# A change to a kernel

A Trainium2 kernel in Tile for eight cores. Each change is traced through the code before it is run; then its result is given, and at the end why.

## The inputs

From the reference program:

~~~python
kernel_name = 'mk_xattn_seq_d2_seqx_r2_b4c051'
~~~

The reference program's inputs, by name, type and shape, before any split over the cores:

~~~text
x: bfloat16 [4, 1024, 512]
ctx_1024: bfloat16 [4, 64, 512]
L0_xattn_Wq_s: bfloat16 [16, 512, 32]
L0_xattn_bq_s: bfloat16 [16, 32]
L0_xattn_Wk_s: bfloat16 [16, 512, 32]
L0_xattn_bk_s: bfloat16 [16, 32]
L0_xattn_Wv_s: bfloat16 [16, 512, 32]
L0_xattn_bv_s: bfloat16 [16, 32]
L0_xattn_W1: bfloat16 [512, 512]
L0_xattn_b1: bfloat16 [512]
L0_xattn_g1: bfloat16 [512]
L0_xattn_be1: bfloat16 [512]
L0_xattn_Wq_c: bfloat16 [16, 512, 32]
L0_xattn_bq_c: bfloat16 [16, 32]
L0_xattn_Wk_c: bfloat16 [16, 512, 32]
L0_xattn_bk_c: bfloat16 [16, 32]
L0_xattn_Wv_c: bfloat16 [16, 512, 32]
L0_xattn_bv_c: bfloat16 [16, 32]
L0_xattn_W2: bfloat16 [512, 512]
L0_xattn_b2: bfloat16 [512]
L0_xattn_g2: bfloat16 [512]
L0_xattn_be2: bfloat16 [512]
L0_xattn_g3: bfloat16 [512]
L0_xattn_be3: bfloat16 [512]
L0_xattn_Wf1: bfloat16 [512, 2048]
L0_xattn_bf1: bfloat16 [2048]
L0_xattn_Wf2: bfloat16 [2048, 512]
L0_xattn_bf2: bfloat16 [512]
L1_xattn_Wt: bfloat16 [512, 512]
L1_xattn_bt: bfloat16 [512]
L1_xattn_Wv: bfloat16 [512, 512]
L1_xattn_bv: bfloat16 [512]
L1_xattn_Wg: bfloat16 [512, 1024]
L1_xattn_bg: bfloat16 [512]
L1_xattn_gamma: bfloat16 [512]
L1_xattn_beta: bfloat16 [512]
~~~

## The kernel

This version passes the check below.

~~~python
import numpy as np
import ml_dtypes
from concourse import mybir, bass
from concourse.libnrt import PhysicalAddress, get_dma_mask_from_physical, logical_to_physical_core_id
F = mybir.ActivationFunctionType
A = mybir.AluOpType
AX = mybir.AxisListType
BF = mybir.dt.bfloat16
F32 = mybir.dt.float32
SC = float(np.sqrt(32.0))
def input_shard_spec():
    b = (("core_a", "core_b"), None, None)
    return {"x": b, "ctx_1024": b}
def phys_of(arm, rank):
    return logical_to_physical_core_id(arm.logical - arm.logical % 8 + rank, arm.node_id_4, trn_type="TRN2")
def xfer(arm, rank, src, dst, sem, n):
    m = get_dma_mask_from_physical(arm.pa.phys, phys_of(arm, rank))
    es = [e for e in range(16) if m >> e & 1][:n]
    assert len(es) == n
    pa = PhysicalAddress.from_phys(phys_of(arm, rank))
    return bass.RemoteDMATransfer(dma_engine_mask=sum(1 << e for e in es), srcs=[src],
                                  dsts=[bass.Dst(dst, rid=pa.rid, pnc=pa.pnc, write_sem=sem)])
def const_arrays():
    i128 = np.eye(128)
    mask = np.zeros((2, 128, 64))
    for c in range(2):
        for k in range(64):
            mask[c, k, k:] = 1
            mask[c, 64 + k, min(64, k + 1 - c):] = 1
    E = np.zeros((128, 4, 32))
    SEL = np.zeros((128, 4, 128))
    EC = np.zeros((128, 8, 128))
    for g in range(4):
        E[:, g, g] = 1
        for r in range(4):
            SEL[32 * r + g, g, 32 * r:32 * r + 32] = 1
            hp, i = divmod(r, 2)
            EC[64 * i:64 * i + 64, 2 * g + hp, 32 * r + g] = 1
            if g == 0:
                EC[64 * i:64 * i + 64, hp, 32 * r + 4:32 * r + 32] = 1
    E[:, 0, 4:] = 1
    c2 = np.concatenate([E.reshape(128, -1), SEL.reshape(128, -1), EC.reshape(128, -1)], 1)
    b = ml_dtypes.bfloat16
    return i128.astype(b), mask.astype(b), c2.astype(b)
def kernel(tc, ins, outs):
    nc = tc.nc
    out = outs[0]
    L0 = lambda n: ins["L0_xattn_" + n]
    L1 = lambda n: ins["L1_xattn_" + n]
    identd, maskd, c2d = [nc.inline_tensor(a, name=n) for a, n in zip(const_arrays(), ("identd", "maskd", "c2d"))]
    with tc.sbuf_pool(name="sb", bufs=1) as sb, tc.psum_pool(name="ps", bufs=1) as pp, \
            nc.allow_non_contiguous_dma("parameter columns"):
        KS = sb.tile([128, 2, 4, 512], BF, name="KS")
        Vb = sb.tile([128, 8, 512], BF, name="Vb")
        A8 = sb.tile([128, 8], F32, name="A8")
        every = sb.tile([128, 8, 4, 512], BF, name="every")
        shared = [KS[:, 1], Vb[64:128], A8[:, 4:8], every[:]]
        with tc.collective(replica_groups=[list(range(8))], shared_outs=shared, sems=7) as cc:
            body(tc, nc, ins, out, L0, L1, identd, maskd, c2d, sb, pp, KS, Vb, A8, every, cc)
def body(tc, nc, ins, out, L0, L1, identd, maskd, c2d, sb, pp, KS, Vb, A8, every, cc):
    V, S, T, G = nc.vector, nc.scalar, nc.tensor, nc.gpsimd
    dma = nc.sync.dma_start
    def st(shape, dt, name, tag=None, bufs=1):
        return sb.tile(shape, dt, name=name, tag=tag or name, bufs=bufs)
    def mmt(shape, dt=F32, tag="mm"):
        return pp.tile(shape, dt, name=tag, tag=tag, bufs=2)
    def mm(o, lhsT, rhs, start, stop):
        T.matmul(o, lhsT=lhsT, rhs=rhs, start=start, stop=stop, skip_group_check=True)
    def send_pair(src, dst, i, n=16):
        for arm in tc.SwitchCoreId([mybir.EngineType.Pool], n=128):
            r = arm.logical % 8
            cc.remote_dma_fused([xfer(arm, r ^ 1, src, dst, cc.sems[i].sem, n)])
        cc.wait_inc(cc.sems[i], n, acquire=[dst])
    S.preload_act_table_set("natural_log_exp_and_others")
    pid = nc.sync.partition_id()
    xt = st([128, 4, 512], BF, "xt")
    xsrc = ins["x"][0].rearrange("(t p two) c -> two p t c", p=128, two=2)[bass.ds(pid % 2, 1)].rearrange("o p t c -> p (o t) c")
    for t in range(4):
        dma(out=xt[:, t, :], in_=xsrc[:, t, :])
    ident = st([128, 128], BF, "ident")
    S.dma_start(out=ident[:], in_=identd[:, :])
    def col4(n, eng):
        a = st([128, 4], BF, n + "b")
        eng.dma_start(out=a[:], in_=L0(n).rearrange("(p j) -> p j", j=4))
        return a
    gb = {n: col4(n, S) for n in ("g1", "be1")}
    def wqkv(n, tag=None, eng=nc.sync):
        w = st([128, 16, 4, 32], BF, n, tag)
        eng.dma_start(out=w[:], in_=L0(n).rearrange("h (p j) d -> p h j d", j=4))
        return w
    def jhd(w, n, tag):
        o = st([128, 4, 512], BF, n, tag)
        for j in range(4):
            G.tensor_copy(o[:, j, :].rearrange("p (h d) -> p h d", d=32), w[:, :, j, :])
        return o
    Wk = jhd(wqkv("Wk_s", "wraw", S), "Wkt", "wA")
    Wv = wqkv("Wv_s", "wB")
    Wq = jhd(wqkv("Wq_s", "OT"), "Wqt", "wC")
    mask = st([128, 64], BF, "mask")
    dma(out=mask[:], in_=maskd[bass.ds(pid % 2, 1)].rearrange("o p c -> (o p) c"))
    NR = 40
    PR = st([NR, 128], BF, "PR")
    row = 0
    cidx = {}
    for n, src, k in (("bq_s", L0("bq_s").rearrange("h d -> (h d)"), 4), ("bq_c", L0("bq_c").rearrange("h d -> (h d)"), 4), ("bv_s", L0("bv_s").rearrange("h d -> (h d)"), 4),
                      ("bv_c", L0("bv_c").rearrange("h d -> (h d)"), 4), ("bf1", L0("bf1"), 16), ("bv", L1("bv"), 4), ("bt", L1("bt"), 4)):
        dma(out=PR[row:row + k, :], in_=src.rearrange("(g p) -> g p", p=128))
        cidx[n] = row
        row += k
    c2 = st([128, 128 + 512 + 1024], BF, "c2")
    dma(out=c2[:], in_=c2d[:, :])
    E_ = [c2[:, 32 * g:32 * g + 32] for g in range(4)]
    SEL = [c2[:, 128 + 128 * g:256 + 128 * g] for g in range(4)]
    EC = [c2[:, 640 + 128 * q:768 + 128 * q] for q in range(8)]
    for n in ("g2", "be2", "g3", "be3"):
        gb[n] = col4(n, nc.sync)
    ctx = st([64, 512], BF, "ctx")
    dma(out=ctx[:], in_=ins["ctx_1024"][0])
    Wkc = jhd(wqkv("Wk_c", "wraw"), "Wkct", "Wkct")
    Wvc = wqkv("Wv_c")
    def wfull(ap, n, k, tag=None):
        w = st([128, k, ap.shape[1]], BF, n, tag)
        dma(out=w[:], in_=ap.rearrange("(g p) n -> p g n", p=128))
        return w
    W1 = wfull(L0("W1"), "W1", 4)
    rows = st([1, 3, 512], BF, "rows")
    for i, ap in enumerate((L0("b1"), L0("b2"), L1("bg"))):
        dma(out=rows[:, i, :], in_=ap.rearrange("(o n) -> o n", o=1))
    Wt = wfull(L1("Wt"), "Wt", 4)
    Wg = wfull(L1("Wg"), "Wg", 4)
    Wf1 = st([128, 4, 2048], BF, "Wf1")
    dma(out=Wf1[:], in_=L0("Wf1").rearrange("(p j) n -> p j n", j=4))
    Wf2 = wfull(L0("Wf2"), "Wf2", 16)
    bcr = {}
    for n, ap in (("bf2", L0("bf2")), ("gamma", L1("gamma")), ("beta", L1("beta"))):
        bcr[n] = st([128, 512], BF, n + "_bc")
        dma(out=bcr[n][:], in_=ap[:].partition_broadcast(128))
    eps = st([128, 1], F32, "eps")
    V.memset(eps[:], 1e-5)
    mhalf = st([128, 1], F32, "mhalf")
    V.memset(mhalf[:], -0.5)
    one1 = st([1, 128], BF, "one1")
    V.memset(one1[:], 1.0)
    onef = st([128, 128], F32, "onef")
    G.memset(onef[:], 1.0)
    KcBD = st([128, 4, 2, 128], BF, "KcBD")
    VcBD = st([128, 4, 2, 128], BF, "VcBD")
    G.memset(KcBD[:], 0.0)
    G.memset(VcBD[:], 0.0)
    gf = {}
    for n in gb:
        gf[n] = st([128, 4], F32, n + "f")
    def stats(src):
        s6 = st([128, 6], F32, "s6", bufs=4)
        mv = st([128, 2], F32, "mv", bufs=6)
        V.bn_stats(s6[:], src)
        V.bn_aggr(mv[:], s6[:])
        return mv
    def rstd_act(mv):
        S.activation(mv[:, 1:2], mv[:, 1:2], F.Ln, bias=eps[:])
        S.activation(mv[:, 1:2], mv[:, 1:2], F.Exp, scale=-0.5)
    def ln_T(srcs, g, be, dst, evac):
        pT = mmt([128, 4, 256], BF)
        for i, src in enumerate(srcs):
            mv = stats(src)
            rstd_act(mv)
            xn = st([128, 512], BF, "xn", bufs=3)
            V.tensor_scalar(xn[:], src, mv[:, 0:1], mv[:, 1:2], op0=A.subtract, op1=A.mult)
            for j in range(4):
                T.transpose(pT[:, j, 128 * i:128 * i + 128], xn[:, j::4], ident[:])
        for j in range(4):
            if evac[j] == "v":
                V.tensor_scalar(dst[:, j, :], pT[:, j, :], g[:, j:j + 1], be[:, j:j + 1], op0=A.mult, op1=A.add)
            else:
                S.activation(dst[:, j, :], pT[:, j, :], F.Identity, scale=g[:, j:j + 1], bias=be[:, j:j + 1])
    for n in ("g1", "be1"):
        V.tensor_copy(gf[n][:], gb[n][:])
    xT1 = st([128, 4, 512], BF, "xT1")
    for h in range(2):
        ln_T([xt[:, 2 * h, :], xt[:, 2 * h + 1, :]], gf["g1"], gf["be1"], xT1[:, :, 256 * h:256 * h + 256], "vsvs")
    for g in range(4):
        ps = mmt([128, 512], tag="s")
        for j in range(4):
            mm(ps[:], Wk[:, j, 128 * g:128 * g + 128], xT1[:, j, :], j == 0, j == 3)
        (V.tensor_copy if g % 2 else S.copy)(KS[:, 0, g, :], ps[:])
    send_pair(KS[:, 0], KS[:, 1], 0)
    KT = st([128, 4, 8, 2, 64], BF, "KT")
    for sl in range(2):
        for g in range(4):
            V.tensor_copy(KT[:, g, :, sl, :], KS[:, sl, g, :].rearrange("p (k c) -> p k c", c=64))
    for t in range(4):
        ps = mmt([128, 512], tag="s")
        for j in range(4):
            mm(ps[:], xT1[:, j, 128 * t:128 * t + 128], Wv[:, :, j, :], j == 0, j == 3)
        V.tensor_copy(Vb[0:64, 2 * t, :], ps[0:64, :])
        S.copy(Vb[0:64, 2 * t + 1, :], ps[64:128, :])
    send_pair(Vb[0:64], Vb[64:128], 1)
    pcol = mmt([128, NR], BF)
    T.transpose(pcol[:], PR[:], ident[0:NR, 0:NR])
    cols = st([128, NR], F32, "cols")
    V.tensor_copy(cols[:], pcol[:])
    col = lambda n, k: cols[:, cidx[n] + k:cidx[n] + k + 1]
    QT = st([128, 4, 512], BF, "QT")
    for g in range(4):
        ps = mmt([128, 512], tag="s")
        for j in range(4):
            mm(ps[:], Wq[:, j, 128 * g:128 * g + 128], xT1[:, j, :], j == 0, j == 3)
        if g % 2:
            V.tensor_scalar(QT[:, g, :], ps[:], col("bq_s", g), None, op0=A.add)
        else:
            S.activation(QT[:, g, :], ps[:], F.Identity, bias=col("bq_s", g))
    OT = st([128, 4, 512], BF, "OT")
    def normalise(D, Ou, dst):
        Rf = st([128, 256], F32, "Rf")
        V.reciprocal(Rf[:], D)
        Rb = st([128, 256], BF, "Rb")
        V.tensor_copy(Rb[:], Rf[:])
        for gg in range(2):
            B = mmt([128, 2, 256])
            for k in range(2):
                mm(B[:, k, :], SEL[2 * gg + k], Rb[:], True, True)
            V.tensor_tensor(dst[:, 2 * gg:2 * gg + 2, :], Ou[:, 2 * gg:2 * gg + 2, :], B[:], op=A.mult)
    def attn(h):
        q0 = 256 * h
        units = [[0, 1, 3], [2]] if h == 0 else [[0, 1], [2, 3], [4, 5, 7], [6]]
        D = pp.tile([128, 256], F32, name="D", tag="D", bufs=1)
        Ou = st([128, 4, 256], BF, "Ou")
        for g in range(4):
            O = pp.tile([128, 256], F32, name="O", tag="O", bufs=1)
            for ui, u in enumerate(units):
                lay, off = [], 0
                for kb in u:
                    lo = max(q0, 64 * kb)
                    n = q0 + 256 - lo
                    lay.append((kb, lo, n, off))
                    off += n
                P = st([128, 4, 512], BF, "P", bufs=2)
                for hp in range(2):
                    Sp = pp.tile([128, 2, 512], F32, name="s", tag="s", bufs=2)
                    for kb, lo, n, of in lay:
                        for i in range(2):
                            r = 2 * hp + i
                            mm(Sp[:, i, of:of + n], KT[32 * r:32 * r + 32, g, kb].rearrange("p s c -> p (s c)"),
                               QT[32 * r:32 * r + 32, g, lo:lo + n], True, True)
                    S.activation(P[:, 2 * hp:2 * hp + 2, 0:off], Sp[:, :, 0:off], F.Exp, scale=SC)
                for kb, lo, n, of in lay:
                    if kb >= 4 * h:
                        G.tensor_tensor(P[:, :, of:of + 64], P[:, :, of:of + 64],
                                        mask[:].unsqueeze(1).to_broadcast([128, 4, 64]), op=A.mult)
                for kb, lo, n, of in lay:
                    first = kb == 0
                    last = ui == len(units) - 1 and kb == u[-1]
                    for r in range(4):
                        mm(O[32 * r:32 * r + 32, lo - q0:], Vb[:, kb, 128 * g + 32 * r:128 * g + 32 * r + 32],
                           P[:, r, of:of + n], first, last)
                    for r in range(4):
                        mm(D[32 * r:32 * r + 32, lo - q0:], E_[g], P[:, r, of:of + n], first and g == 0, last and g == 3)
            V.tensor_copy(Ou[:, g, :], O[:])
        normalise(D[:], Ou, OT[:, :, q0:q0 + 256])
    attn(0)
    ctxT = st([128, 4, 64], BF, "ctxT")
    pT = mmt([128, 4, 64], BF)
    for j in range(4):
        T.transpose(pT[:, j, :], ctx[:, j::4], ident[0:64, 0:64])
    V.tensor_copy(ctxT[:], pT[:])
    ps = mmt([128, 4, 64])
    for g in range(4):
        for j in range(4):
            mm(ps[:, g, :], Wkc[:, j, 128 * g:128 * g + 128], ctxT[:, j, :], j == 0, j == 3)
    for r in range(4):
        V.tensor_copy(KcBD[32 * r:32 * r + 32, :, r // 2, 64 * (r % 2):64 * (r % 2) + 64], ps[32 * r:32 * r + 32])
    ps = mmt([64, 4, 2, 2, 32])
    for j in range(4):
        mm(ps[:].rearrange("p a b c d -> p (a b c d)"), ctxT[:, j, :], Wvc[:, :, j, :], j == 0, j == 3)
    for hp in range(2):
        for i in range(2):
            V.tensor_copy(VcBD[64 * i:64 * i + 64, :, hp, 64 * hp + 32 * i:64 * hp + 32 * i + 32], ps[:, :, hp, i, :])
    W2 = wfull(L0("W2"), "W2", 4, "wA")
    Wqc = jhd(wqkv("Wq_c", "wraw"), "Wqct", "wB")
    for n in ("g2", "be2", "g3", "be3"):
        G.tensor_copy(gf[n][:], gb[n][:])
    colb = st([128, 12, 128], BF, "colb")
    for i, n in enumerate(("bv_s", "bv_c", "bt")):
        for g in range(4):
            G.tensor_scalar(colb[:, 4 * i + g, :], onef[:], col(n, g), None, op0=A.mult)
    bbc = st([128, 2, 512], F32, "bbc")
    for i, w in enumerate((W1, W2)):
        ps = mmt([128, 512])
        for g in range(4):
            mm(ps[:], colb[:, 4 * i + g, :], w[:, g, :], g == 0, False)
        mm(ps[:], one1[:], rows[:, i, :], False, True)
        V.tensor_copy(bbc[:, i, :], ps[:])
    R = st([128, 4, 512], F32, "R")
    for t in range(4):
        G.tensor_tensor(R[:, t, :], xt[:, t, :], bbc[:, 0, :], op=A.add)
    Wvl = wfull(L1("Wv"), "Wvl", 4, "wraw")
    s64 = st([64, 128], BF, "s64")
    G.memset(s64[:], 1.0 / 64)
    ps = mmt([128, 512])
    mm(ps[:], s64[:], ctx[:], True, True)
    pooled = st([128, 512], F32, "pooled", "cbc")
    V.tensor_copy(pooled[:], ps[:])
    vpc = st([128, 4], F32, "vpc")
    junk = st([128, 512], BF, "junk")
    for t in range(4):
        V.tensor_tensor_reduce(out=junk[:], in0=Wvl[:, t, :], in1=pooled[:], scale=1.0, scalar=0.0, op0=A.mult, op1=A.add,
                               accum_out=vpc[:, t:t + 1])
    V.tensor_tensor(vpc[:], vpc[:], cols[:, cidx["bv"]:cidx["bv"] + 4], op=A.add)
    def col_to_bc(c4, dst, scale):
        ps = mmt([128, 512])
        for t in range(4):
            dg = st([128, 128], F32, "dg", bufs=2)
            G.tensor_scalar(dg[:], ident[:], c4[:, t:t + 1], scale, op0=A.mult, op1=A.mult)
            mm(ps[:, 128 * t:128 * t + 128], onef[:], dg[:], True, True)
        V.tensor_copy(dst[:], ps[:])
    vph = st([128, 512], F32, "vph")
    col_to_bc(vpc, vph, 0.5)
    vpl = st([128, 4], F32, "vpl")
    vphi = st([128, 4], BF, "vphi")
    G.tensor_copy(vphi[:], vpc[:])
    G.tensor_tensor(vpl[:], vpc[:], vphi[:], op=A.subtract)
    vphf = st([128, 4], F32, "vphf")
    G.tensor_copy(vphf[:], vphi[:])
    vcb = st([128, 8, 128], BF, "vcb", "Ou")
    for t in range(4):
        G.tensor_scalar(vcb[:, t, :], onef[:], vphf[:, t:t + 1], None, op0=A.mult)
        G.tensor_scalar(vcb[:, 4 + t, :], onef[:], vpl[:, t:t + 1], None, op0=A.mult)
    ps = mmt([128, 512])
    for k in range(8):
        mm(ps[:], vcb[:, k, :], Wt[:, k % 4, :], k == 0, k == 7)
    u = st([128, 512], F32, "u")
    V.tensor_copy(u[:], ps[:])
    wc = st([128, 4], F32, "wc")
    for t in range(4):
        V.tensor_tensor_reduce(out=junk[:], in0=Wg[:, t, 512:1024], in1=vph[:], scale=1.0, scalar=0.0, op0=A.mult, op1=A.add,
                               accum_out=wc[:, t:t + 1])
    wbc = st([128, 512], F32, "wbc")
    col_to_bc(wc, wbc, 2.0)
    WgT = st([128, 4, 512], BF, "WgT", "Wv_c")
    for k in range(4):
        pT = mmt([128, 512], BF)
        for t in range(4):
            T.transpose(pT[:, 128 * t:128 * t + 128], Wg[:, t, 128 * k:128 * k + 128], ident[:])
        V.tensor_copy(WgT[:, k, :], pT[:])
    ps = mmt([128, 512])
    for k in range(4):
        mm(ps[:], colb[:, 8 + k, :], WgT[:, k, :], k == 0, False)
    mm(ps[:], one1[:], rows[:, 2, :], False, True)
    cbc = st([128, 512], F32, "cbc")
    V.tensor_copy(cbc[:], ps[:])
    MT = st([128, 4, 512], BF, "MT", "wC")
    for j in range(4):
        ps = mmt([128, 512])
        for k in range(4):
            mm(ps[:], Wt[:, k, j::4], WgT[:, k, :], k == 0, k == 3)
        V.tensor_copy(MT[:, j, :], ps[:])
    attn(1)
    zpre = st([128, 4, 512], F32, "zpre", "Wg")
    def post(h):
        tl = (2 * h, 2 * h + 1)
        ts = slice(256 * h, 256 * h + 256)
        for t in tl:
            ps = mmt([128, 512])
            for g in range(4):
                mm(ps[:], OT[:, g, 128 * t:128 * t + 128], W1[:, g, :], g == 0, g == 3)
            V.tensor_tensor(R[:, t, :], ps[:], R[:, t, :], op=A.add)
        xT = st([128, 4, 256], BF, "xT", bufs=2)
        ln_T([R[:, t, :] for t in tl], gf["g2"], gf["be2"], xT, "vvvv")
        for t in tl:
            G.tensor_tensor(R[:, t, :], R[:, t, :], bbc[:, 1, :], op=A.add)
        QcT = st([128, 4, 256], BF, "QcT", "QcT")
        for gg in range(2):
            ps = mmt([128, 2, 256])
            for k in range(2):
                g = 2 * gg + k
                for j in range(4):
                    mm(ps[:, k, :], Wqc[:, j, 128 * g:128 * g + 128], xT[:, j, :], j == 0, j == 3)
            for k in range(2):
                g = 2 * gg + k
                V.tensor_scalar(QcT[:, g, :], ps[:, k, :], col("bq_c", g), None, op0=A.add)
        Pc = st([128, 8, 256], BF, "Pc", "Wkct")
        for g in range(4):
            ps = mmt([128, 2, 256])
            for hp in range(2):
                mm(ps[:, hp, :], KcBD[:, g, hp, :], QcT[:, g, :], True, True)
            S.activation(Pc[:, 2 * g:2 * g + 2, :], ps[:], F.Exp, scale=SC)
        Ou = st([128, 4, 256], BF, "Ou2", "xT", 2)
        for gg in range(2):
            ps = mmt([128, 2, 256])
            for k in range(2):
                g = 2 * gg + k
                for hp in range(2):
                    mm(ps[:, k, :], VcBD[:, g, hp, :], Pc[:, 2 * g + hp, :], hp == 0, hp == 1)
            V.tensor_copy(Ou[:, 2 * gg:2 * gg + 2, :], ps[:])
        D = mmt([128, 256])
        for q in range(8):
            mm(D[:], EC[q], Pc[:, q, :], q == 0, q == 7)
        OcT = st([128, 4, 256], BF, "OcT", "QcT")
        normalise(D[:], Ou, OcT)
        for i, t in enumerate(tl):
            ps = mmt([128, 512])
            for g in range(4):
                mm(ps[:], OcT[:, g, 128 * i:128 * i + 128], W2[:, g, :], g == 0, g == 3)
            V.tensor_tensor(R[:, t, :], ps[:], R[:, t, :], op=A.add)
        xT = st([128, 4, 256], BF, "xT", bufs=2)
        ln_T([R[:, t, :] for t in tl], gf["g3"], gf["be3"], xT, "vvvv")
        for t in tl:
            G.tensor_tensor(R[:, t, :], R[:, t, :], bcr["bf2"][:], op=A.add)
        hT = KS[:].rearrange("p s g c -> p (s g c)").rearrange("p (m c) -> p m c", c=256)
        for mp in range(8):
            ps = mmt([128, 2, 256])
            for k in range(2):
                m = 2 * mp + k
                for j in range(4):
                    mm(ps[:, k, :], Wf1[:, j, 128 * m:128 * m + 128], xT[:, j, :], j == 0, j == 3)
                if (k == 0) if h == 0 else (k == 0):
                    V.tensor_scalar(hT[:, m, :], ps[:, k, :], col("bf1", m), 0.0, op0=A.add, op1=A.max)
                else:
                    S.activation(hT[:, m, :], ps[:, k, :], F.Relu, bias=col("bf1", m))
        for i, t in enumerate(tl):
            ps = mmt([128, 512], tag="s")
            for m in range(16):
                mm(ps[:], hT[:, m, 128 * i:128 * i + 128], Wf2[:, m, :], m == 0, m == 15)
            V.tensor_tensor(R[:, t, :], ps[:], R[:, t, :], op=A.add)
            V.tensor_tensor_reduce(out=junk[:], in0=R[:, t, :], in1=u[:], scale=1.0, scalar=0.0, op0=A.mult, op1=A.add,
                                   accum_out=A8[:, t:t + 1])
    def gate_pre(h):
        tl = (2 * h, 2 * h + 1)
        xT = st([128, 4, 256], BF, "xT", bufs=2)
        pT = mmt([128, 4, 256], BF)
        for i, t in enumerate(tl):
            xn = st([128, 512], BF, "xn", bufs=3)
            G.tensor_copy(xn[:], R[:, t, :])
            for j in range(4):
                T.transpose(pT[:, j, 128 * i:128 * i + 128], xn[:, j::4], ident[:])
        S.copy(xT[:], pT[:])
        for i, t in enumerate(tl):
            ps = mmt([128, 512])
            for j in range(4):
                mm(ps[:], xT[:, j, 128 * i:128 * i + 128], MT[:, j, :], j == 0, j == 3)
            V.tensor_tensor(zpre[:, t, :], ps[:], cbc[:], op=A.add)
    post(0)
    post(1)
    send_pair(A8[:, 0:4], A8[:, 4:8], 2, 4)
    gate_pre(0)
    gate_pre(1)
    S.preload_act_table_set("exp_and_others")
    mx = st([128, 1], F32, "mx")
    V.tensor_reduce(out=mx[:], in_=A8[:], op=A.max, axis=AX.X)
    identf = st([128, 128], F32, "identf")
    G.tensor_copy(identf[:], ident[:])
    p1 = mmt([1, 128])
    mm(p1[:], mx[:], identf[:], True, True)
    m1 = st([1, 1], F32, "m1")
    V.tensor_reduce(out=m1[:], in_=p1[:], op=A.max, axis=AX.X)
    p2 = mmt([128, 1])
    mm(p2[:], onef[0:1, :], m1[:], True, True)
    m2 = st([128, 1], F32, "m2")
    V.tensor_scalar(m2[:], p2[:], -2.0, None, op0=A.mult)
    e8 = st([128, 8], F32, "e8")
    es = st([128, 1], F32, "es")
    S.activation(e8[:], A8[:], F.Exp, scale=2.0, bias=m2[:], accum_out=es[:])
    p3 = mmt([128, 1])
    mm(p3[:], onef[:], es[:], True, True)
    ri = st([128, 1], F32, "ri")
    V.reciprocal(ri[:], p3[:])
    rc = st([128, 4], F32, "rc")
    V.tensor_scalar(rc[:], e8[:, 0:4], ri[:], None, op0=A.mult)
    pid0 = pid
    zz = st([128, 2, 512], F32, "zz", "xt")
    fins = st([128, 4, 512], BF, "fins", "xT1")
    for t in range(4):
        z = zz[:, t % 2]
        V.scalar_tensor_tensor(z, wbc[:], rc[:, t:t + 1], zpre[:, t, :], op0=A.mult, op1=A.add)
        S.activation(z, z, F.Tanh, scale=0.5)
        V.scalar_tensor_tensor(z, z, 1.0, vph[:], op0=A.add, op1=A.mult)
        V.scalar_tensor_tensor(R[:, t, :], z, rc[:, t:t + 1], R[:, t, :], op0=A.mult, op1=A.add)
        mv = stats(R[:, t, :])
        G.tensor_scalar(mv[:, 1:2], mv[:, 1:2], 1e-5, None, op0=A.add)
        G.tensor_tensor(mv[:, 1:2], mv[:, 1:2], mhalf[:], op=A.pow)
        fin = fins[:, t]
        V.tensor_scalar(fin, R[:, t, :], mv[:, 0:1], mv[:, 1:2], op0=A.subtract, op1=A.mult)
        V.tensor_tensor(fin, fin, bcr["gamma"][:], op=A.mult)
        V.tensor_tensor(fin, fin, bcr["beta"][:], op=A.add)
        for arm in tc.SwitchCoreId([mybir.EngineType.Pool], n=256):
            r = arm.logical % 8
            n = 16 if r < 4 else 8
            cc.remote_dma_fused([xfer(arm, 0, fin, every[:, r, t, :], cc.sems[3 + t].sem, n)])
            if r == 0:
                cc.wait_inc(cc.sems[3 + t], 16 * 4 + 8 * 4, acquire=[every[:, :, t, :]])
        ov = out.rearrange("b (t p two) c -> p t two b c", p=128, two=2)
        for c in range(2):
            dma(out=ov[:, t, c], in_=every[:, c::2, t, :], cond=pid == 0)
~~~

## The check

Each version is built for the chip and then run in the instruction-level simulator with its race detector on. The run must end, and the outputs must be finite and agree with the reference within bounds. A version can fail by a data race, a semaphore race, a deadlock, NaN or inf, wrong values, a read of memory that it has not written, or a refusal by the build. The simulator fills memory that was never written with NaN and refuses most reads of bytes that still belong to an earlier tile. Tile gives a tile its slot at its first write; tiles of one tag take their slots in the order in which the code first writes them, while other ready work may be reordered; a deadlock over slots is found when the kernel is built.

## Change 1, to the kernel above

~~~diff
--- before.py
+++ after.py
@@ -22,11 +22,10 @@
                                   dsts=[bass.Dst(dst, rid=pa.rid, pnc=pa.pnc, write_sem=sem)])
 def const_arrays():
     i128 = np.eye(128)
-    mask = np.zeros((2, 128, 64))
-    for c in range(2):
-        for k in range(64):
-            mask[c, k, k:] = 1
-            mask[c, 64 + k, min(64, k + 1 - c):] = 1
+    mask = np.zeros((3, 128, 128))
+    for k in range(128):
+        mask[0, k, k + 1:] = 1
+        mask[1:, k, k:] = 1
     E = np.zeros((128, 4, 32))
     SEL = np.zeros((128, 4, 128))
     EC = np.zeros((128, 8, 128))
@@ -51,10 +50,10 @@
     with tc.sbuf_pool(name="sb", bufs=1) as sb, tc.psum_pool(name="ps", bufs=1) as pp, \
             nc.allow_non_contiguous_dma("parameter columns"):
         KS = sb.tile([128, 2, 4, 512], BF, name="KS")
-        Vb = sb.tile([128, 8, 512], BF, name="Vb")
+        Vb = sb.tile([128, 2, 4, 512], BF, name="Vb")
         A8 = sb.tile([128, 8], F32, name="A8")
         every = sb.tile([128, 8, 4, 512], BF, name="every")
-        shared = [KS[:, 1], Vb[64:128], A8[:, 4:8], every[:]]
+        shared = [KS[:, 1], Vb[:, 1], A8[:, 4:8], every[:]]
         with tc.collective(replica_groups=[list(range(8))], shared_outs=shared, sems=7) as cc:
             body(tc, nc, ins, out, L0, L1, identd, maskd, c2d, sb, pp, KS, Vb, A8, every, cc)
 def body(tc, nc, ins, out, L0, L1, identd, maskd, c2d, sb, pp, KS, Vb, A8, every, cc):
@@ -84,29 +83,39 @@
         eng.dma_start(out=a[:], in_=L0(n).rearrange("(p j) -> p j", j=4))
         return a
     gb = {n: col4(n, S) for n in ("g1", "be1")}
-    def wqkv(n, tag=None, eng=nc.sync):
+    def wqkv(n, tag=None, gate=None):
         w = st([128, 16, 4, 32], BF, n, tag)
-        eng.dma_start(out=w[:], in_=L0(n).rearrange("h (p j) d -> p h j d", j=4))
+        if gate is not None:
+            V.tensor_copy(w[0:1, 0, 0, 0:1], gate)
+        dma(out=w[:], in_=L0(n).rearrange("h (p j) d -> p h j d", j=4))
         return w
     def jhd(w, n, tag):
         o = st([128, 4, 512], BF, n, tag)
         for j in range(4):
             G.tensor_copy(o[:, j, :].rearrange("p (h d) -> p h d", d=32), w[:, :, j, :])
         return o
-    Wk = jhd(wqkv("Wk_s", "wraw", S), "Wkt", "wA")
+    def wfull(ap, n, k, tag=None, gate=None):
+        w = st([128, k, ap.shape[1]], BF, n, tag)
+        if gate is not None:
+            V.tensor_copy(w[0:1, 0, 0:1], gate)
+        dma(out=w[:], in_=ap.rearrange("(g p) n -> p g n", p=128))
+        return w
+    Wk = jhd(wqkv("Wk_s", "wraw"), "Wkt", "wA")
     Wv = wqkv("Wv_s", "wB")
-    Wq = jhd(wqkv("Wq_s", "OT"), "Wqt", "wC")
-    mask = st([128, 64], BF, "mask")
-    dma(out=mask[:], in_=maskd[bass.ds(pid % 2, 1)].rearrange("o p c -> (o p) c"))
     NR = 40
     PR = st([NR, 128], BF, "PR")
     row = 0
     cidx = {}
-    for n, src, k in (("bq_s", L0("bq_s").rearrange("h d -> (h d)"), 4), ("bq_c", L0("bq_c").rearrange("h d -> (h d)"), 4), ("bv_s", L0("bv_s").rearrange("h d -> (h d)"), 4),
-                      ("bv_c", L0("bv_c").rearrange("h d -> (h d)"), 4), ("bf1", L0("bf1"), 16), ("bv", L1("bv"), 4), ("bt", L1("bt"), 4)):
-        dma(out=PR[row:row + k, :], in_=src.rearrange("(g p) -> g p", p=128))
+    for n, src, k in (("bq_s", L0("bq_s").rearrange("h d -> (h d)"), 4), ("bq_c", L0("bq_c").rearrange("h d -> (h d)"), 4),
+                      ("bv_s", L0("bv_s").rearrange("h d -> (h d)"), 4), ("bv_c", L0("bv_c").rearrange("h d -> (h d)"), 4),
+                      ("bf1", L0("bf1"), 16), ("bv", L1("bv"), 4), ("bt", L1("bt"), 4)):
+        nc.scalar.dma_start(out=PR[row:row + k, :], in_=src.rearrange("(g p) -> g p", p=128))
         cidx[n] = row
         row += k
+    Wq = jhd(wqkv("Wq_s", "OT"), "Wqt", "wC")
+    mask = st([128, 2, 128], BF, "mask")
+    dma(out=mask[:, 1, :], in_=maskd[bass.ds(pid % 2, 1)].rearrange("o p c -> (o p) c"))
+    dma(out=mask[:, 0, :], in_=maskd[2])
     c2 = st([128, 128 + 512 + 1024], BF, "c2")
     dma(out=c2[:], in_=c2d[:, :])
     E_ = [c2[:, 32 * g:32 * g + 32] for g in range(4)]
@@ -116,25 +125,9 @@
         gb[n] = col4(n, nc.sync)
     ctx = st([64, 512], BF, "ctx")
     dma(out=ctx[:], in_=ins["ctx_1024"][0])
-    Wkc = jhd(wqkv("Wk_c", "wraw"), "Wkct", "Wkct")
-    Wvc = wqkv("Wv_c")
-    def wfull(ap, n, k, tag=None):
-        w = st([128, k, ap.shape[1]], BF, n, tag)
-        dma(out=w[:], in_=ap.rearrange("(g p) n -> p g n", p=128))
-        return w
-    W1 = wfull(L0("W1"), "W1", 4)
     rows = st([1, 3, 512], BF, "rows")
     for i, ap in enumerate((L0("b1"), L0("b2"), L1("bg"))):
         dma(out=rows[:, i, :], in_=ap.rearrange("(o n) -> o n", o=1))
-    Wt = wfull(L1("Wt"), "Wt", 4)
-    Wg = wfull(L1("Wg"), "Wg", 4)
-    Wf1 = st([128, 4, 2048], BF, "Wf1")
-    dma(out=Wf1[:], in_=L0("Wf1").rearrange("(p j) n -> p j n", j=4))
-    Wf2 = wfull(L0("Wf2"), "Wf2", 16)
-    bcr = {}
-    for n, ap in (("bf2", L0("bf2")), ("gamma", L1("gamma")), ("beta", L1("beta"))):
-        bcr[n] = st([128, 512], BF, n + "_bc")
-        dma(out=bcr[n][:], in_=ap[:].partition_broadcast(128))
     eps = st([128, 1], F32, "eps")
     V.memset(eps[:], 1e-5)
     mhalf = st([128, 1], F32, "mhalf")
@@ -177,24 +170,23 @@
         V.tensor_copy(gf[n][:], gb[n][:])
     xT1 = st([128, 4, 512], BF, "xT1")
     for h in range(2):
-        ln_T([xt[:, 2 * h, :], xt[:, 2 * h + 1, :]], gf["g1"], gf["be1"], xT1[:, :, 256 * h:256 * h + 256], "vsvs")
+        ln_T([xt[:, 2 * h, :], xt[:, 2 * h + 1, :]], gf["g1"], gf["be1"], xT1[:, :, 256 * h:256 * h + 256], "ssss" if h == 0 else "vvvv")
     for g in range(4):
         ps = mmt([128, 512], tag="s")
         for j in range(4):
             mm(ps[:], Wk[:, j, 128 * g:128 * g + 128], xT1[:, j, :], j == 0, j == 3)
         (V.tensor_copy if g % 2 else S.copy)(KS[:, 0, g, :], ps[:])
     send_pair(KS[:, 0], KS[:, 1], 0)
-    KT = st([128, 4, 8, 2, 64], BF, "KT")
-    for sl in range(2):
-        for g in range(4):
-            V.tensor_copy(KT[:, g, :, sl, :], KS[:, sl, g, :].rearrange("p (k c) -> p k c", c=64))
+    Wkc = jhd(wqkv("Wk_c", "wraw", KS[0:1, 0, 3, 0:1]), "Wkct", "Wkct")
     for t in range(4):
         ps = mmt([128, 512], tag="s")
         for j in range(4):
             mm(ps[:], xT1[:, j, 128 * t:128 * t + 128], Wv[:, :, j, :], j == 0, j == 3)
-        V.tensor_copy(Vb[0:64, 2 * t, :], ps[0:64, :])
-        S.copy(Vb[0:64, 2 * t + 1, :], ps[64:128, :])
-    send_pair(Vb[0:64], Vb[64:128], 1)
+        (V.tensor_copy if t % 2 else S.copy)(Vb[:, 0, t, :], ps[:])
+    send_pair(Vb[:, 0], Vb[:, 1], 1)
+    late = Vb[0:1, 0, 3, 0:1]
+    Wvc = wqkv("Wv_c", None, late)
+    W1 = wfull(L0("W1"), "W1", 4, None, late)
     pcol = mmt([128, NR], BF)
     T.transpose(pcol[:], PR[:], ident[0:NR, 0:NR])
     cols = st([128, NR], F32, "cols")
@@ -222,40 +214,55 @@
             V.tensor_tensor(dst[:, 2 * gg:2 * gg + 2, :], Ou[:, 2 * gg:2 * gg + 2, :], B[:], op=A.mult)
     def attn(h):
         q0 = 256 * h
-        units = [[0, 1, 3], [2]] if h == 0 else [[0, 1], [2, 3], [4, 5, 7], [6]]
+        parts = [[0, 1]] if h == 0 else [[0, 1], [2, 3]]
+        O = pp.tile([128, 2, 256], F32, name="O", tag="O", bufs=1)
         D = pp.tile([128, 256], F32, name="D", tag="D", bufs=1)
         Ou = st([128, 4, 256], BF, "Ou")
-        for g in range(4):
-            O = pp.tile([128, 256], F32, name="O", tag="O", bufs=1)
-            for ui, u in enumerate(units):
-                lay, off = [], 0
-                for kb in u:
-                    lo = max(q0, 64 * kb)
-                    n = q0 + 256 - lo
-                    lay.append((kb, lo, n, off))
-                    off += n
-                P = st([128, 4, 512], BF, "P", bufs=2)
+        order = []
+        if h == 0:
+            order = [("s", g, 0, 0) for g in range(3)]
+            for g in range(4):
+                if g == 1:
+                    order.append(("s", 3, 0, 0))
+                order += [("s", g, 1, 0), ("v", g, 0, 0), ("v", g, 1, 0)]
+        else:
+            for g in range(4):
+                for sl in range(2):
+                    for u in range(2):
+                        order += [("s", g, sl, u), ("v", g, sl, u)]
+        Ps = {}
+        for kind, g, sl, u in order:
+            lay, off = [], 0
+            for t in parts[u]:
+                lo = max(q0, 128 * t)
+                lay.append((t, lo, q0 + 256 - lo, off))
+                off += q0 + 256 - lo
+            if kind == "s":
+                P = Ps[g, sl, u] = st([128, 4, 512], BF, "P", bufs=4)
                 for hp in range(2):
                     Sp = pp.tile([128, 2, 512], F32, name="s", tag="s", bufs=2)
-                    for kb, lo, n, of in lay:
+                    for t, lo, n, of in lay:
                         for i in range(2):
                             r = 2 * hp + i
-                            mm(Sp[:, i, of:of + n], KT[32 * r:32 * r + 32, g, kb].rearrange("p s c -> p (s c)"),
+                            mm(Sp[:, i, of:of + n], KS[32 * r:32 * r + 32, sl, g, 128 * t:128 * t + 128],
                                QT[32 * r:32 * r + 32, g, lo:lo + n], True, True)
                     S.activation(P[:, 2 * hp:2 * hp + 2, 0:off], Sp[:, :, 0:off], F.Exp, scale=SC)
-                for kb, lo, n, of in lay:
-                    if kb >= 4 * h:
-                        G.tensor_tensor(P[:, :, of:of + 64], P[:, :, of:of + 64],
-                                        mask[:].unsqueeze(1).to_broadcast([128, 4, 64]), op=A.mult)
-                for kb, lo, n, of in lay:
-                    first = kb == 0
-                    last = ui == len(units) - 1 and kb == u[-1]
-                    for r in range(4):
-                        mm(O[32 * r:32 * r + 32, lo - q0:], Vb[:, kb, 128 * g + 32 * r:128 * g + 32 * r + 32],
-                           P[:, r, of:of + n], first, last)
-                    for r in range(4):
-                        mm(D[32 * r:32 * r + 32, lo - q0:], E_[g], P[:, r, of:of + n], first and g == 0, last and g == 3)
-            V.tensor_copy(Ou[:, g, :], O[:])
+                for t, lo, n, of in lay:
+                    if t >= 2 * h:
+                        V.tensor_tensor(P[:, :, of:of + 128], P[:, :, of:of + 128],
+                                        mask[:, sl, :].unsqueeze(1).to_broadcast([128, 4, 128]), op=A.mult)
+                continue
+            P = Ps.pop((g, sl, u))
+            for t, lo, n, of in lay:
+                first = t == 0 and sl == 0
+                last = sl == 1 and t == 2 * h + 1
+                for r in range(4):
+                    mm(O[32 * r:32 * r + 32, g % 2, lo - q0:], Vb[:, sl, t, 128 * g + 32 * r:128 * g + 32 * r + 32],
+                       P[:, r, of:of + n], first, last)
+                for r in range(4):
+                    mm(D[32 * r:32 * r + 32, lo - q0:], E_[g], P[:, r, of:of + n], first and g == 0, last and g == 3)
+            if last:
+                V.tensor_copy(Ou[:, g, :], O[:, g % 2, :])
         normalise(D[:], Ou, OT[:, :, q0:q0 + 256])
     attn(0)
     ctxT = st([128, 4, 64], BF, "ctxT")
@@ -275,25 +282,33 @@
     for hp in range(2):
         for i in range(2):
             V.tensor_copy(VcBD[64 * i:64 * i + 64, :, hp, 64 * hp + 32 * i:64 * hp + 32 * i + 32], ps[:, :, hp, i, :])
+    Wqc = jhd(wqkv("Wq_c", "wraw"), "Wqct", "wB")
     W2 = wfull(L0("W2"), "W2", 4, "wA")
-    Wqc = jhd(wqkv("Wq_c", "wraw"), "Wqct", "wB")
+    Wt = wfull(L1("Wt"), "Wt", 4)
+    Wg = wfull(L1("Wg"), "Wg", 4)
+    Wvl = wfull(L1("Wv"), "Wvl", 4, "wraw")
+    Wf1 = st([128, 4, 2048], BF, "Wf1")
+    dma(out=Wf1[:], in_=L0("Wf1").rearrange("(p j) n -> p j n", j=4))
+    Wf2 = wfull(L0("Wf2"), "Wf2", 16)
+    bcr = {}
+    for n, ap in (("bf2", L0("bf2")), ("gamma", L1("gamma")), ("beta", L1("beta"))):
+        bcr[n] = st([128, 512], BF, n + "_bc")
+        dma(out=bcr[n][:], in_=ap[:].partition_broadcast(128))
     for n in ("g2", "be2", "g3", "be3"):
         G.tensor_copy(gf[n][:], gb[n][:])
-    colb = st([128, 12, 128], BF, "colb")
-    for i, n in enumerate(("bv_s", "bv_c", "bt")):
-        for g in range(4):
-            G.tensor_scalar(colb[:, 4 * i + g, :], onef[:], col(n, g), None, op0=A.mult)
+    colh = st([128, NR], BF, "colh")
+    V.tensor_copy(colh[:], cols[:])
+    colb = lambda n, k: colh[:, cidx[n] + k:cidx[n] + k + 1].to_broadcast([128, 128])
     bbc = st([128, 2, 512], F32, "bbc")
-    for i, w in enumerate((W1, W2)):
+    for i, (n, w) in enumerate((("bv_s", W1), ("bv_c", W2))):
         ps = mmt([128, 512])
         for g in range(4):
-            mm(ps[:], colb[:, 4 * i + g, :], w[:, g, :], g == 0, False)
+            mm(ps[:], colb(n, g), w[:, g, :], g == 0, False)
         mm(ps[:], one1[:], rows[:, i, :], False, True)
         V.tensor_copy(bbc[:, i, :], ps[:])
     R = st([128, 4, 512], F32, "R")
     for t in range(4):
         G.tensor_tensor(R[:, t, :], xt[:, t, :], bbc[:, 0, :], op=A.add)
-    Wvl = wfull(L1("Wv"), "Wvl", 4, "wraw")
     s64 = st([64, 128], BF, "s64")
     G.memset(s64[:], 1.0 / 64)
     ps = mmt([128, 512])
@@ -315,19 +330,12 @@
         V.tensor_copy(dst[:], ps[:])
     vph = st([128, 512], F32, "vph")
     col_to_bc(vpc, vph, 0.5)
-    vpl = st([128, 4], F32, "vpl")
-    vphi = st([128, 4], BF, "vphi")
-    G.tensor_copy(vphi[:], vpc[:])
-    G.tensor_tensor(vpl[:], vpc[:], vphi[:], op=A.subtract)
-    vphf = st([128, 4], F32, "vphf")
-    G.tensor_copy(vphf[:], vphi[:])
-    vcb = st([128, 8, 128], BF, "vcb", "Ou")
-    for t in range(4):
-        G.tensor_scalar(vcb[:, t, :], onef[:], vphf[:, t:t + 1], None, op0=A.mult)
-        G.tensor_scalar(vcb[:, 4 + t, :], onef[:], vpl[:, t:t + 1], None, op0=A.mult)
+    vhl = st([128, 8], BF, "vhl")
+    V.tensor_copy(vhl[:, 0:4], vpc[:])
+    V.tensor_tensor(vhl[:, 4:8], vpc[:], vhl[:, 0:4], op=A.subtract)
     ps = mmt([128, 512])
     for k in range(8):
-        mm(ps[:], vcb[:, k, :], Wt[:, k % 4, :], k == 0, k == 7)
+        mm(ps[:], vhl[:, k:k + 1].to_broadcast([128, 128]), Wt[:, k % 4, :], k == 0, k == 7)
     u = st([128, 512], F32, "u")
     V.tensor_copy(u[:], ps[:])
     wc = st([128, 4], F32, "wc")
@@ -344,7 +352,7 @@
         V.tensor_copy(WgT[:, k, :], pT[:])
     ps = mmt([128, 512])
     for k in range(4):
-        mm(ps[:], colb[:, 8 + k, :], WgT[:, k, :], k == 0, False)
+        mm(ps[:], colb("bt", k), WgT[:, k, :], k == 0, False)
     mm(ps[:], one1[:], rows[:, 2, :], False, True)
     cbc = st([128, 512], F32, "cbc")
     V.tensor_copy(cbc[:], ps[:])
@@ -356,6 +364,7 @@
         V.tensor_copy(MT[:, j, :], ps[:])
     attn(1)
     zpre = st([128, 4, 512], F32, "zpre", "Wg")
+    xT3 = st([128, 2, 4, 256], BF, "xT3", "xT1")
     def post(h):
         tl = (2 * h, 2 * h + 1)
         ts = slice(256 * h, 256 * h + 256)
@@ -402,10 +411,13 @@
             for g in range(4):
                 mm(ps[:], OcT[:, g, 128 * i:128 * i + 128], W2[:, g, :], g == 0, g == 3)
             V.tensor_tensor(R[:, t, :], ps[:], R[:, t, :], op=A.add)
-        xT = st([128, 4, 256], BF, "xT", bufs=2)
+        xT = xT3[:, h]
         ln_T([R[:, t, :] for t in tl], gf["g3"], gf["be3"], xT, "vvvv")
         for t in tl:
             G.tensor_tensor(R[:, t, :], R[:, t, :], bcr["bf2"][:], op=A.add)
+    def ffn(h):
+        tl = (2 * h, 2 * h + 1)
+        xT = xT3[:, h]
         hT = KS[:].rearrange("p s g c -> p (s g c)").rearrange("p (m c) -> p m c", c=256)
         for mp in range(8):
             ps = mmt([128, 2, 256])
@@ -441,10 +453,13 @@
             V.tensor_tensor(zpre[:, t, :], ps[:], cbc[:], op=A.add)
     post(0)
     post(1)
+    ffn(0)
+    gate_pre(0)
+    ffn(1)
     send_pair(A8[:, 0:4], A8[:, 4:8], 2, 4)
-    gate_pre(0)
+    dummy = st([1, 1], F32, "dummy")
+    S.activation(dummy[:], R[0:1, 3, 0:1], F.Tanh)
     gate_pre(1)
-    S.preload_act_table_set("exp_and_others")
     mx = st([128, 1], F32, "mx")
     V.tensor_reduce(out=mx[:], in_=A8[:], op=A.max, axis=AX.X)
     identf = st([128, 128], F32, "identf")
~~~

### Trace

1. The hunks in order.
 - `const_arrays`: mask becomes [3,128,128].
 - `Vb` becomes [128,2,4,512], and the shared part is `Vb[:, 1]`.
 - `wqkv` and `wfull` gain `gate`, a one-element VectorE write ahead of the DMA. The `PR` loads move to the ACT queue. `mask` becomes [128,2,128].
 - Loads of Wk_c, Wv_c, W1, Wt, Wg, Wf1, Wf2 and the broadcast rows move later.
 - The LN evacuation strings change. `KT` is removed, and V is stored whole per tile.
 - `attn` is rewritten: `O` is [128,2,256], `P` has 4 slots, keys come from `KS`, and the mask multiply moves to VectorE.
 - `colb` and `vcb` become broadcast columns of `colh` and `vhl`.
 - `post` is split into `post` and `ffn`, with `xT3` in tag "xT1". `gate_pre(0)` moves ahead of `ffn(1)`. A Tanh on `dummy` replaces a table preload.

2. Mask values. Tokens are split by `"(t p two) c -> two p t c"`, so column q of core parity c is token 2q+c. Own keys need k <= q: `maskd[2]`, set by `mask[1:, k, k:] = 1`, goes to `mask[:, 0, :]`. Partner keys on parity 0 are 2k+1 <= 2q, so k < q: `maskd[0]` starts at k+1. On parity 1 they are 2k <= 2q+1, so k <= q: `maskd[1]` is inclusive. All three agree, and slice 1 of `KS` and `Vb` is always the partner's.

3. Layout of K and V. `KS[32r.., sl, g, 128*t:128*t+128]` holds keys 128t..128t+127 as columns. `Vb[:, 0, t, :]` takes all 128 rows of `ps`, made from `xT1[:, j, 128*t:128*t+128]`, so partition p is the same key. The partner's copies have the same shapes. `send_pair(Vb[:, 0], Vb[:, 1], 1)` waits for 16 on `sems[1]` and acquires `Vb[:, 1]`, the new shared range. The semaphore indices 0 to 6 are unchanged.

4. Loop of `attn(0)`. `parts=[[0,1]]`: t=0 gives lo=0, n=256, of=0; t=1 gives lo=128, n=128, of=256; off=384. Masked columns are 0:128 and 256:384, the two diagonals. Exp writes 0:384, and nothing beyond is read. The order is s00 s10 s20 s01 v00 v01 s30 s11 v10 v11 s21 v20 v21 s31 v30 v31. Each pop follows its store.

5. Loop of `attn(1)`. u=0: t=0,1 both have lo=256, n=256, off=512, exactly a bank per `Sp[:, i]`. u=1: t=2 has n=256, and t=3 has lo=384, n=128, of=256. The mask applies at t=2,3. `last` is true only at sl=1, t=3, the final trip of v(g,1,1), so the copy of `Ou` fires once per g. On v(g,1,0) the value left by the loop is False.

6. Do four P slots run out? After s01 the live set is 00,10,20,01. v00 and v01 free two; s30 and s11 take them. The peak is four. If slots were handed out in rotation, s11 would want the slot of s10, freed by v10. The score matmuls of s11 need only the two "s" tiles, so v10 can still run and exp(s11) follows. No cycle either way.

7. PSUM. "s" takes 2 slots × 2 banks, "mm" 2, `O` 512 fp32 = 1, and D 1: 8 banks. Row tiles: `Sp[:, 0]` gets only r=2hp and `Sp[:, 1]` only r=2hp+1, so no bank has two row tiles within one tile's life. PV matmuls use K=128 and differ only in column tile.

8. `O` holds two heads' groups in one bank. The Trainium skill's PSUM page says a first matmul's flag clears bits over the whole bank for the written quadrants, so does g=1's start break g=0? v(g,·) trips are consecutive, and group g ends before `first` of g+1. Clearing touches bits, not data, so half 0 still reads right. Within a group the start matmul (t=0, sl=0) is 256 wide, and all later ones add inside it. `D` starts once, at g=0. Closed.

9. VectorE reads `O[:, g % 2, :]` while PE may write the other half of that bank. This would be a collision if unordered. Both are accesses to one tile, and dependencies within a tensor are serialised by bank between two engines. The alternate halves buy no overlap but cause no race.

10. Slots of other tags, first writes in code order.
 - wraw: Wk_s, Wk_c, Wq_c, Wvl; each predecessor's last reader (a Pool copy) precedes in code.
 - wA: Wkt then W2. wB: Wv_s then Wqct. wC: Wqt then MT. "OT": raw Wq then OT. "Wv_c": Wvc then WgT. "Wg": Wg then zpre. "Ou": attn(0), attn(1), with `vcb` gone.
 - "xT1": xT1 last read for QT, then xT3 written in `post`, last read in `ffn(1)`, then fins.
 - "xT" (2 slots): xT, Ou2, xT, Ou2, then the gate tiles. `gate_pre(0)` uses R rows 0,1, complete after `ffn(0)`.

 No tag asks for a slot whose release lies later in code.

11. Gates. `V.tensor_copy(w[0:1, 0, 0, 0:1], gate)` reads `KS[0:1,0,3,0:1]`, written by the g=3 evacuation; `late` reads `Vb[0:1,0,3,0:1]`, written at t=3. Both shapes are [1,1]. The DMA then overwrites the element as an ordered write-after-write. SyncE waits on VectorE, which waits on nothing behind these DMAs.

12. Moved definitions. W1 and W2 precede the `bbc` loop; Wvl precedes `vpc`; Wt and Wg precede `u` and `wc`; Wf1, Wf2 and `bcr` precede `post`; Wvc precedes its context matmul. `PR` is 16+16+4+4=40 rows, all loaded before its transpose. Every read has an earlier writer.

13. Broadcast operands. `colh[:, k:k+1].to_broadcast([128, 128])` is a stationary operand with column step 0. The Trainium skill's TensorE page allows a column step of -1023 to 1024 for the fast weight load, and 0 lies in it; partitions still come from dim 0. It is bf16, like W1. The values equal the old `colb`, since `cols` came from bf16. `vhl[:, 4:8]` is `vpc` minus its rounded half, stored bf16, as `vpl` ended up in `vcb`. No sum is taken in low precision.

14. `hT` overwrites `KS`, now read until `attn(1)`. `ffn(0)` follows both `post` calls, and each `post` needs OT, hence attention. Arrival of `KS[:, 1]` was acquired before the attention reads. Could the outgoing read of `KS[:, 0]` still be pending? It is a traced source of `remote_dma_fused`, so its access is recorded like any other; the printed lines do not show how its end is signalled.

15. `dummy` takes tanh of `R[0:1, 3, 0:1]`, already written by `ffn(1)`; the later write to R is ordered after it. Is a table missing without the preload? The Trainium skill's ScalarE page says the back end places a load before each activation needing one. Nothing reads `dummy`. A8's send follows all eight-column inputs it needs: own columns 0:4 are written in `ffn(0)` and `ffn(1)`.

16. Space: P grows 8 KiB, KT frees 8 KiB, `colb` frees 3 KiB; mask, colh, vhl and dummy add about half a KiB. Use falls.

17. No fault followed from any step. The riskiest new access is the two-group `O` bank, closed by `first = t == 0 and sl == 0` with consecutive v trips and the copy under `if last`. Next is the step-0 stationary operand. The forecast is that the version passes.

Verdict before the run: it passes the check (chance of passing: 84 in 100).

### Result

The version passed the check.

## Why change 1 passed

A near version produced NaN or inf:

~~~text
concourse.bass_interp.WorkerFailure: Worker process crashed during simulation: 1 (exit code 1), 2 (exit code 1), 3 (exit code 1), 4 (exit code 1), 5 (exit code 1), 6 (exit code 1), 7 (exit code 1), 8 (exit code 1)
Worker 1 raised bass_rust.NonfiniteError: Rf_849 has 31744 nonfinite elements, 96.875%
(The other workers' errors are in this exception's `raised`, and on stderr.)
~~~

From that version to this one:

~~~diff
--- before.py
+++ after.py
@@ -63,5 +63,5 @@
         return sb.tile(shape, dt, name=name, tag=tag or name, bufs=bufs)
     def mmt(shape, dt=F32, tag="mm"):
-        return pp.tile(shape, dt, name=tag, tag=tag, bufs=3 if tag == "mm" else 2)
+        return pp.tile(shape, dt, name=tag, tag=tag, bufs=2)
     def mm(o, lhsT, rhs, start, stop):
         T.matmul(o, lhsT=lhsT, rhs=rhs, start=start, stop=stop, skip_group_check=True)
@@ -216,5 +216,6 @@
         q0 = 256 * h
         parts = [[0, 1]] if h == 0 else [[0, 1], [2, 3]]
-        OD = pp.tile([128, 2, 256], F32, name="OD", tag="OD", bufs=1)
+        O = pp.tile([128, 2, 256], F32, name="O", tag="O", bufs=1)
+        D = pp.tile([128, 256], F32, name="D", tag="D", bufs=1)
         Ou = st([128, 4, 256], BF, "Ou")
         order = []
@@ -257,11 +258,11 @@
                 last = sl == 1 and t == 2 * h + 1
                 for r in range(4):
-                    mm(OD[32 * r:32 * r + 32, 0, lo - q0:], Vb[:, sl, t, 128 * g + 32 * r:128 * g + 32 * r + 32],
+                    mm(O[32 * r:32 * r + 32, g % 2, lo - q0:], Vb[:, sl, t, 128 * g + 32 * r:128 * g + 32 * r + 32],
                        P[:, r, of:of + n], first, last)
                 for r in range(4):
-                    mm(OD[32 * r:32 * r + 32, 1, lo - q0:], E_[g], P[:, r, of:of + n], first and g == 0, last and g == 3)
+                    mm(D[32 * r:32 * r + 32, lo - q0:], E_[g], P[:, r, of:of + n], first and g == 0, last and g == 3)
             if last:
-                V.tensor_copy(Ou[:, g, :], OD[:, 0, :])
-        normalise(OD[:, 1, :], Ou, OT[:, :, q0:q0 + 256])
+                V.tensor_copy(Ou[:, g, :], O[:, g % 2, :])
+        normalise(D[:], Ou, OT[:, :, q0:q0 + 256])
     attn(0)
     ctxT = st([128, 4, 64], BF, "ctxT")
~~~

The weakest place is PSUM accumulation across heads. `D` stays open over g = 0 to 3 (`first and g == 0`), while `O` restarts for every g. The Trainium skill's PSUM page decides it: a start matmul clears the written bits of its whole 2 KiB bank in the quadrants it writes, and the next matmul without a start then overwrites.

This version gives `O` and `D` separate tiles, and two live tiles never share a bank, so `O`'s restarts leave `D` alone. The two halves of `O` do share a bank. They survive because group g is finished before g+1 starts, and a clear leaves data untouched.

The near version put both in `OD`, one bank. There the start of `OD[..., 0, ...]` at each of g = 1, 2 and 3 cleared the bits of `OD[..., 1, ...]`, so the first sum matmul of that g replaced what the earlier groups had left, and after g=3 only the sums of g=3 remained. `E_[3]` has ones only in column 3 (columns 4 and up belong to `E_[0]`), so 31 of every 32 rows became 0. `V.reciprocal` makes those infinite: 124 × 256 = 31744 of 32768, or 96.875%, exactly the message for `Rf_849`. The third "mm" buffer did not cause it.

The trace in hindsight. The forecast was right. Steps 7 and 8 decided it: step 7 counts one bank for `O` and one for `D`, and step 8 applies the whole-bank clear to the two halves of `O`, with "`D` starts once, at g=0". Step 8 never says outright that `D` would be lost in `O`'s bank; the separate count in step 7 carries that. Step 14 rested partly on what the printed lines do not show, how the send of `KS[:, 0]` signals its end. The pass settles, for the build and the simulator only, the four P slots of step 6, the step-0 stationary operand of step 13 and the reuse of `KS` in step 14. A chip run is not run.

To carry over. When a change packs PSUM accumulators into one tile, list every start flag in that bank and quadrant, and check that none fires while another sum there still has matmuls to add.
